# A change to a kernel

A Trainium2 kernel in Tile. Each change is traced through the code before it is run; then its result is given, and at the end why.

## The reference

~~~python
import numpy as np
import jax
import jax.numpy as jnp
def _softmax(x, axis=-1):
    return jax.nn.softmax(x, axis=axis)
def _gelu(x):
    return jax.nn.gelu(x, approximate=True)
def _silu(x):
    return jax.nn.silu(x)
def _sigmoid(x):
    return jax.nn.sigmoid(x)
def _layernorm(x, axis=-1, eps=1e-05):
    m = jnp.mean(x, axis=axis, keepdims=True)
    v = jnp.var(x, axis=axis, keepdims=True)
    return (x - m) / jnp.sqrt(v + eps)
def _scatter_add(tgt, idx, src, axis=0):
    return tgt.at[idx].add(src)
def _segment_sum(src, seg, n):
    return jax.ops.segment_sum(src, seg, n)
kernel_name = 'mk_seq_preln_d1_jaxref_r8_dd3721'
def setup_inputs(seed: int=0):
    np.random.seed(seed)
    _w = jnp.asarray
    def _L0_attn_setup():
        import jax, jax.numpy as jnp
        import numpy as np
        B, L, D_IN, D_OUT, H, WIN = (1, 256, 128, 128, 16, 64)
        D_H = D_OUT // H
        key = jax.random.key(seed)
        ks = jax.random.split(key, 5)
        s = 0.02
        return {'x': jax.random.normal(ks[0], (B, L, D_IN), dtype=jnp.float32), 'Wq': jax.random.normal(ks[1], (D_IN, D_OUT), dtype=jnp.float32) * s, 'Wk': jax.random.normal(ks[2], (D_IN, D_OUT), dtype=jnp.float32) * s, 'Wv': jax.random.normal(ks[3], (D_IN, D_OUT), dtype=jnp.float32) * s, 'Wo': jax.random.normal(ks[4], (D_OUT, D_IN), dtype=jnp.float32) * s}
    _L0_attn_in = _L0_attn_setup()
    def _L0_ffn_setup():
        import jax, jax.numpy as jnp
        import numpy as np
        TOP_K = 2
        CAPACITY_FACTOR = 1.0
        key = jax.random.key(seed)
        ks = jax.random.split(key, 4)
        sl, bs, hs, ffn, E = (256, 8, 128, 512, 8)
        x = jax.random.normal(ks[0], (sl, bs, hs), dtype=jnp.float32)
        w_router = jax.random.normal(ks[1], (hs, E), dtype=jnp.float32) * 0.02
        w1 = jax.random.normal(ks[2], (E, hs, ffn), dtype=jnp.float32) * 0.02
        w2 = jax.random.normal(ks[3], (E, ffn, hs), dtype=jnp.float32) * 0.02
        bias = jnp.zeros((1, 1, hs), dtype=jnp.float32)
        return {'x': x, 'w_router': w_router, 'w1': w1, 'w2': w2, 'bias': bias}
    _L0_ffn_in = _L0_ffn_setup()
    _d = {'L0_attn_x': _L0_attn_in['x'], 'L0_attn_Wq': _L0_attn_in['Wq'], 'L0_attn_Wk': _L0_attn_in['Wk'], 'L0_attn_Wv': _L0_attn_in['Wv'], 'L0_attn_Wo': _L0_attn_in['Wo'], 'L0_ffn_w_router': _L0_ffn_in['w_router'], 'L0_ffn_w1': _L0_ffn_in['w1'], 'L0_ffn_w2': _L0_ffn_in['w2'], 'L0_ffn_bias': _L0_ffn_in['bias']}
    _x0 = _d['L0_attn_x']
    _d['L0_attn_x'] = jax.random.normal(jax.random.fold_in(jax.random.key(seed), 1), (8, 1024, 128), dtype=_x0.dtype)
    del _x0
    return _d
def reference(L0_attn_x, L0_attn_Wq, L0_attn_Wk, L0_attn_Wv, L0_attn_Wo, L0_ffn_w_router, L0_ffn_w1, L0_ffn_w2, L0_ffn_bias):
    def _L0_attn_ref(x, Wq, Wk, Wv, Wo):
        import jax, jax.numpy as jnp
        import numpy as np
        B, L, D_IN, D_OUT, H, WIN = (1, 256, 128, 128, 16, 64)
        D_H = D_OUT // H
        Bx, Lx, _ = x.shape
        W = min(WIN, Lx)
        scale = D_H ** (-0.5)
        def split_heads(t):
            return t.reshape(Bx, Lx, H, D_H).transpose(0, 2, 1, 3)
        q = split_heads(x @ Wq)
        k = split_heads(x @ Wk)
        v = split_heads(x @ Wv)
        offsets = jnp.arange(W) - (W - 1)
        idx = jnp.arange(Lx)[:, None] + offsets[None, :]
        invalid = idx < 0
        idx = jnp.clip(idx, 0, Lx - 1)
        k_win = jnp.take(k, idx, axis=2)
        v_win = jnp.take(v, idx, axis=2)
        scores = jnp.einsum('bhld,bhlwd->bhlw', q, k_win) * scale
        scores = jnp.where(invalid[None, None, :, :], -jnp.inf, scores)
        attn = jax.nn.softmax(scores, axis=-1)
        ctx = jnp.einsum('bhlw,bhlwd->bhld', attn, v_win)
        ctx = ctx.transpose(0, 2, 1, 3).reshape(Bx, Lx, D_OUT)
        return ctx @ Wo
    def _L0_ffn_ref(x, w_router, w1, w2, bias):
        import jax, jax.numpy as jnp
        import numpy as np
        TOP_K = 2
        CAPACITY_FACTOR = 1.0
        sl, bs, hs = x.shape
        E = w_router.shape[1]
        xf = x.reshape(-1, hs)
        T = xf.shape[0]
        capacity = int(CAPACITY_FACTOR * TOP_K * T / E)
        scores = jax.nn.softmax(xf @ w_router, axis=-1)
        expert_weights, top_experts = jax.lax.top_k(scores, TOP_K)
        flat_e = top_experts.reshape(-1)
        flat_w = expert_weights.reshape(-1)
        N = flat_e.shape[0]
        order = jnp.argsort(flat_e, stable=True)
        bin_ids = flat_e[order]
        tpe = jnp.zeros((E,), jnp.int32).at[flat_e].add(1)
        starts = jnp.cumsum(tpe) - tpe
        offsets = jnp.arange(N) - starts[bin_ids]
        valid = offsets < capacity
        slot = jnp.where(valid, bin_ids * capacity + offsets, E * capacity)
        src = order // TOP_K
        xb = jnp.zeros((E * capacity + 1, hs), x.dtype).at[slot].set(xf[src])
        xb = xb[:-1].reshape(E, capacity, hs)
        h = jax.nn.gelu(jnp.einsum('ech,ehf->ecf', xb, w1))
        y = jnp.einsum('ecf,efh->ech', h, w2).reshape(E * capacity, hs)
        yv = jnp.where(valid[:, None], y[jnp.minimum(slot, E * capacity - 1)], 0.0)
        out = jnp.zeros((T, hs), x.dtype).at[src].add(flat_w[order][:, None] * yv)
        return out.reshape(sl, bs, hs) + bias
    x = L0_attn_x
    x = x + _L0_attn_ref(_layernorm(x, axis=-1), L0_attn_Wq, L0_attn_Wk, L0_attn_Wv, L0_attn_Wo)
    x = x + _L0_ffn_ref(_layernorm(x, axis=-1), L0_ffn_w_router, L0_ffn_w1, L0_ffn_w2, L0_ffn_bias)
    return x
_drawn_inputs = setup_inputs
def setup_inputs(seed=0):
    import zlib
    import numpy as np
    out = dict(_drawn_inputs(seed))
    spreads = {'L0_ffn_bias': (0.0, 0.1)}
    factors = {'L0_attn_Wq': 8.0,
     'L0_attn_Wk': 8.0,
     'L0_attn_Wv': 8.0,
     'L0_attn_Wo': 7.971,
     'L0_ffn_w_router': 5.303,
     'L0_ffn_w1': 4.756,
     'L0_ffn_w2': 4.689}
    for name, (base, spread) in spreads.items():
        noise = np.random.default_rng([zlib.crc32(name.encode()), seed]).standard_normal(out[name].shape)
        drawn = base * np.exp(spread * noise) if base else spread * noise
        out[name] = jnp.asarray(drawn.astype(out[name].dtype))
    for name, factor in factors.items():
        out[name] = (out[name] * factor).astype(out[name].dtype)
    return out
~~~

## The kernel

This version passes the check below. Parts that the changes do not touch are left out, as marked.

~~~python
from collections import defaultdict, deque
from contextlib import ExitStack
import concourse.bass as bass
import concourse.tile as tile
from concourse import mybir
from concourse.masks import make_identity
from concourse._compat import with_exitstack
F32 = mybir.dt.float32
BF16 = mybir.dt.bfloat16
I32 = mybir.dt.int32
AF = mybir.ActivationFunctionType
ALU = mybir.AluOpType
AX = mybir.AxisListType
PSUM = bass.MemoryType.PSUM
DRAM = bass.MemoryType.DRAM
P = 128
D = 128
H = 16
DH = D // H
WIN = 64
E = 8
TOP_K = 2
FFN = 512
W = D + 4
EPS = 1e-5
NEG = -1.0e30
NQ = 4
# ... lines 28 to 31 left out
def bc(ap, n):
    return ap.unsqueeze(2).to_broadcast([ap.shape[0], ap.shape[1], n])
def bc_mid(ap, n):
    return ap.unsqueeze(1).to_broadcast([ap.shape[0], n, ap.shape[1]])
@with_exitstack
def kernel_body(
# ... lines 38 to 48 left out
    out: bass.AP,
):
    nc = tc.nc
    B, L, _ = x.shape
    NJ = L // P
    NT = B * NJ
    T = B * L
    CAP = TOP_K * T // E
    NSLOT = E * CAP
    NS = CAP // P
    NW = 2 * NJ
    LP = L + WIN
    HALF = L // 2
    KB = WIN + 32
    SCALE = DH ** -0.5
    const = ctx.enter_context(tc.tile_pool(name="const", bufs=1))
    big = ctx.enter_context(tc.tile_pool(name="big", bufs=1))
    wpool = ctx.enter_context(tc.tile_pool(name="wpool", bufs=2))
    dram = ctx.enter_context(tc.tile_pool(name="dram", bufs=1, space=DRAM))
    xb = dram.tile([NSLOT, W], F32, tag="xb", name="xb")
    acc = dram.tile([T + CAP, D], F32, tag="acc", name="acc")
    def apart(put, group):
        tc.declare_no_dep(put.ins, group=group, reason="no two of them write one row")
        tc.add_to_no_dep_group(group, put.ins)
    def after(ins, of):
        tc.add_manual_dep(
            ins, of.name,
            mybir.DependencyInfo(mybir.DependencyClass.Sync, mybir.DependencyReason.DATA),
            reason="a transfer in step with the tiles",
        )
    def load_w(e):
        w1_sb = wpool.tile([P, FFN], F32, tag="w1", name=f"w1_{e}")
        w2_sb = wpool.tile([P, FFN // P, D], F32, tag="w2", name=f"w2_{e}")
        nc.sync.dma_start(out=w1_sb, in_=w1[e])
        nc.sync.dma_start(out=w2_sb, in_=w2[e].rearrange("(c p) d -> p c d", p=P))
        return w1_sb, w2_sb
    ident = const.tile([P, P], F32, tag="ident", name="ident")
    spare = const.tile([P, NS], F32, tag="spare", name="spare")
    with ExitStack() as ph:
        c1 = ph.enter_context(tc.tile_pool(name="c1", bufs=1))
        xr = ph.enter_context(tc.tile_pool(name="xr", bufs=5))
        a1 = ph.enter_context(tc.tile_pool(name="a1", bufs=1))
        a2 = ph.enter_context(tc.tile_pool(name="a2", bufs=2))
        a3 = ph.enter_context(tc.tile_pool(name="a3", bufs=3))
        ps_u = ph.enter_context(tc.tile_pool(name="ps_u", bufs=3, space=PSUM))
# ... lines 94 to 106 stand in the diff
        wo_sb = c1.tile([P, D + E], F32, tag="wo", name="wo_sb")
        wr_sb = c1.tile([P, E], F32, tag="wr", name="wr_sb")
        bias_sb = c1.tile([P, D], F32, tag="bias", name="bias_sb")
        for t_sb, t_in in (
            (wq_in, wq), (wk_in, wk), (wv_sb[:, 0:D], wv), (wo_sb[:, 0:D], wo),
            (wr_sb, w_router),
        ):
            nc.scalar.dma_start(out=t_sb, in_=t_in)
# ... lines 115 to 120 stand in the diff
        mt_32 = m32[:, KB : KB + 2 * P].rearrange("p (a k) -> p a k", a=2)
        mtf_32 = m32[:, KB + 2 * P : KB + 4 * P].rearrange("p (a k) -> p a k", a=2)
        pad_32 = m32[:, KB + 4 * P :]
        nc.gpsimd.memset(m32, 0.0)
        def select(t, cmp, base, pattern, mult):
            nc.gpsimd.affine_select(
                out=t, in_=t, compare_op=cmp, fill=NEG, base=base,
                pattern=pattern, channel_multiplier=mult,
# ... lines 129 to 135 left out
        select(pad_32, ALU.is_ge, -WIN, [[1, KB]], 32)
        i32s = c1.tile([P, 32], F32, tag="i32s", name="i32s")
        nc.vector.tensor_reduce(
            out=i32s, in_=ident.rearrange("p (g q) -> p q g", g=4), axis=AX.X, op=ALU.add
        )
        i32 = c1.tile([P, 8, 32], BF16, tag="i32", name="i32")
# ... lines 142 to 152 stand in the diff
        nc.vector.tensor_copy(padq, bc(i32s[:, 0:4], 32))
        ms = c1.tile([P, 4, KB], BF16, tag="ms", name="ms")
        mt = c1.tile([P, 2, 2, P], BF16, tag="mt", name="mt")
        padk = c1.tile([P, 4, KB], BF16, tag="padk", name="padk")
        def masks():
# ... lines 158 to 164 left out
            nc.vector.tensor_copy(ms, bc_mid(mall[:, 0:KB], 4))
# ... lines 166 to 168 left out
            nc.vector.tensor_copy(padk, bc_mid(mall[:, KB + 4 * P : 2 * KB + 4 * P], 4))
        wq_sb = c1.tile([P, D], F32, tag="wq", name="wq_sb")
        wk_sb = c1.tile([P, D], F32, tag="wk", name="wk_sb")
        def permute():
            for t_sb, t_in in ((wq_sb, wq_in), (wk_sb, wk_in)):
                nc.scalar.copy(
                    t_sb.rearrange("p (g d r) -> p g d r", g=NQ, r=4),
                    t_in.rearrange("p (g r d) -> p g d r", g=NQ, r=4),
                )
        lt = c1.tile([P, P], F32, tag="lt", name="lt")
        ones = c1.tile([P, P], F32, tag="ones", name="ones")
        nc.gpsimd.memset(ones, 1.0)
# ... lines 181 to 187 stand in the diff
        taken = [c1.tile([P, E], F32, tag=f"taken{i}", name=f"taken{i}") for i in range(2)]
        def late_constants():
            nc.gpsimd.memset(lt, 0.0)
            nc.gpsimd.affine_select(
                out=lt, in_=lt, compare_op=ALU.is_gt, fill=-1.0, base=0,
                pattern=[[1, P]], channel_multiplier=-1,
            )
            for e in range(E):
                nc.gpsimd.memset(rev[:, e : e + 1], float(E - e))
                nc.gpsimd.memset(taken[0][:, e : e + 1], float(e * CAP))
                nc.gpsimd.memset(limit[:, e : e + 1], float((e + 1) * CAP))
            for n, t in go_on.items():
                nc.gpsimd.memset(t, 1.0)
                nc.gpsimd.memset(t[:, 0::n], 0.0)
            tok_i = c1.tile([P, NT], I32, tag="toki", name="tok_i")
            nc.gpsimd.iota(tok_i, pattern=[[P, NT]], base=0, channel_multiplier=1)
            nc.gpsimd.tensor_copy(tok, tok_i)
            nc.gpsimd.memset(zeros, 0.0)
# ... lines 206 to 212 stand in the diff
            nc.tensor.transpose(pw[:, 1, :], wo_sb[:, 0:D], ident)
            wc = wv_sb[:, D:]
            nc.vector.tensor_scalar(wc, pw[:, 0, 0:E], -1.0 / D, None, ALU.mult)
            nc.vector.tensor_tensor(wc, wc, wr_sb, ALU.add)
            woT = a1.tile([P, D], F32, tag="ln_sq", name="woT")
            nc.vector.tensor_copy(woT, pw[:, 1, :])
# ... lines 219 to 245 stand in the diff
        nc.gpsimd.memset(qbd_b[1], 0.0)
        for i in range(2):
            nc.gpsimd.memset(mx_b[i], 0.0)
        class Norm:
            def __init__(self, n, name):
                self.n, self.name = n, name
                self.nm, self.v, self.r, self.nmr = (
                    a2.tile([P, n], F32, tag=f"ln_{k}{n}", name=f"{k}_{name}")
# ... lines 254 to 257 left out
            def root(self, on):
                v, y = self.v, self.r
                h, t = (
                    a2.tile([P, self.n], F32, tag=f"ln_{k}{self.n}", name=f"{k}_{self.name}")
                    for k in ("h", "t")
                )
                nc.vector.tensor_scalar(v, v, 1.0 / D, EPS, ALU.mult, ALU.add)
                yi = y.bitcast(I32)
                nc.vector.tensor_scalar(yi, v.bitcast(I32), 1, None, ALU.logical_shift_right)
                nc.vector.tensor_scalar(yi, yi, -1, 0x5F3759DF, ALU.mult, ALU.add)
                on.tensor_scalar(h, v, -0.5, None, ALU.mult)
                for _ in range(3):
                    on.tensor_tensor(t, y, y, ALU.mult)
                    on.tensor_tensor(t, t, h, ALU.mult)
                    if on is nc.vector:
                        on.scalar_tensor_tensor(y, t, 1.5, y, op0=ALU.add, op1=ALU.mult)
                    else:
                        on.tensor_scalar(t, t, 1.5, None, ALU.add)
                        on.tensor_tensor(y, t, y, ALU.mult)
            def rooted(self):
                nc.vector.tensor_tensor(self.nmr, self.nm, self.r, ALU.mult)
        class Cols:
# ... lines 280 to 294 left out
            def apply(self, rows, out, tiles):
                for j in tiles:
                    nc.scalar.activation(
                        out[:, j], rows[:, j], AF.Identity, bias=self.nmr[:, j : j + 1],
                        scale=self.r[:, j : j + 1],
# ... lines 300 to 303 left out
        xns, qts, ctxs, stds, logits_x = {}, {}, {}, {}, {}
# ... lines 305 to 307 left out
        def turn(b, i):
            pt = ps_t.tile([P, 4, P], F32, tag="pt", name=f"tp_x{b}_{i}")
            for k in range(4):
                nc.tensor.transpose(pt[:, k, :], xns[b][:, 4 * i + k, :], ident)
            nc.vector.tensor_copy(
                xnt_b[b % 2][:, WIN + i * HALF : WIN + (i + 1) * HALF],
                pt.rearrange("p k t -> p (k t)"),
            )
        def queries(b, i):
            if i == 0:
                qts[b] = a2.tile([P, L], F32, tag="qt", name=f"qt_{b}")
            pq = ps_t.tile([P, 512], F32, tag="pt", name=f"pq_{b}_{i}")
# ... lines 320 to 323 left out
            nc.vector.tensor_scalar(
                qts[b][:, i * HALF : (i + 1) * HALF], pq, SCALE, None, ALU.mult
            )
        def keys(b, i):
            pcols = slice(WIN + i * HALF, WIN + (i + 1) * HALF)
            pk = ps_t.tile([P, 512], F32, tag="pt", name=f"pk_{b}_{i}")
            nc.tensor.matmul(pk, lhsT=wk_sb, rhs=xnt_b[b % 2][:, pcols], start=True, stop=True)
            nc.vector.tensor_copy(kt_b[b % 2][:, pcols], pk)
        def values(b, i):
            t0, m = 3 * i, min(3, NJ - 3 * i)
            pv = ps_t.tile([P, 3, D + E], F32, tag="pt", name=f"pv_{b}_{i}")[:, 0:m]
            for k in range(m):
                w0 = WIN + (t0 + k) * P
                nc.tensor.matmul(
                    pv[:, k, :], lhsT=xnt_b[b % 2][:, w0 : w0 + P], rhs=wv_sb,
                    start=True, stop=True,
                )
            if i == 0:
                logits_x[b] = a3.tile([P, NJ, E], F32, tag="lgx", name=f"lgx_{b}")
            nc.vector.tensor_tensor(
                logits_x[b][:, t0 : t0 + m], pv[:, :, D:], bc(stds[b][:, t0 : t0 + m], E),
                ALU.mult,
            )
            for k in range(m):
                own = vbd[:, 2 * (t0 + k) + 1]
# ... lines 349 to 357 stand in the diff
            nc.sync.dma_start(out=wins[64:P, 2 * t0 : 2 * (t0 + m) - 1 : 2], in_=wins[0:64, own])
            up = m if t0 + m < NJ else m - 1
            nc.sync.dma_start(
                out=wins[0:64, 2 * t0 + 2 : 2 * (t0 + up) + 1 : 2],
                in_=wins[64:P, 2 * t0 + 1 : 2 * (t0 + up) : 2],
            )
        def spread(b, i):
            qt, kt, qbd, kbd = qts[b], kt_b[b % 2], qbd_b[i], kbd_b[i]
            for r in range(4):
                nc.sync.dma_start(
                    out=qbd[r::4, r, :], in_=qt[r::4, i * HALF : (i + 1) * HALF]
                )
                nc.sync.dma_start(
                    out=kbd[r::4, r, :], in_=kt[r::4, i * HALF : (i + 1) * HALF + WIN]
# ... lines 372 to 379 stand in the diff
            units = [
                ps_u.tile([P, 2, 512], F32, tag="u", name=f"s_{b}_{j}_{u}") for u in range(2)
            ]
            def place(g, qs):
                return units[g // 2][qs, g % 2, 0 : 4 * KB].rearrange("p (r k) -> p r k", r=4)
            for g in range(NQ):
                nc.tensor.matmul(
                    place(g, slice(0, P)),
                    lhsT=i32[quad(g), 0:4, :].rearrange("p n q -> p (n q)"), rhs=ms[quad(g)],
                    start=True, stop=False, skip_group_check=True, tile_position=(32 * g, 0),
                )
            if j == 0:
                for g in range(NQ):
                    nc.tensor.matmul(
                        place(g, slice(0, P)),
                        lhsT=padq[quad(g)].rearrange("p n q -> p (n q)"), rhs=padk[quad(g)],
                        start=False, stop=False, skip_group_check=True,
                        tile_position=(32 * g, 0),
                    )
            for blk in range(4):
                for g in range(NQ):
                    q0 = j * P + 32 * blk
                    nc.tensor.matmul(
                        place(g, slice(32 * blk, 32 * (blk + 1))),
                        lhsT=qt[quad(g), q0 : q0 + 32],
                        rhs=kbd[quad(g), :, c0 + 32 * blk : c0 + 32 * blk + KB],
                        start=False, stop=True, skip_group_check=True,
                        tile_position=(32 * g, 32 * blk),
# ... lines 408 to 428 stand in the diff
            pr = a2.tile([P, NQ, 2, 4, 64], F32, tag="pr", name=f"pr_{b}_{j}")
            units = [
                ps_u.tile([P, 2, 2, 4, 64], F32, tag="u", name=f"t_{b}_{j}_{u}")
                for u in range(2)
            ]
            for hq in range(2):
                for g in range(NQ):
                    to = units[g // 2][:, g % 2, :, :, 32 * hq : 32 * (hq + 1)]
                    if j:
                        nc.tensor.matmul(
                            to, lhsT=mt[quad(g), 0, hq, :],
                            rhs=i32[quad(g)].rearrange("p (w r) q -> p w r q", w=2),
                            start=hq == 0, stop=False, skip_group_check=True,
                            tile_position=(32 * g, 0),
                        )
                        continue
                    for w in range(2):
                        nc.tensor.matmul(
                            to[:, w], lhsT=mt[quad(g), 1 - w, hq, :], rhs=i32[quad(g), 0:4],
                            start=hq == 0 and w == 0, stop=False, skip_group_check=True,
                            tile_position=(32 * g, 0),
                        )
            for w in range(2):
                q0 = j * P + 64 * w
                c0 = q0 % HALF
                for g in range(NQ):
                    nc.tensor.matmul(
                        units[g // 2][:, g % 2, w], lhsT=kt[quad(g), q0 : q0 + P],
                        rhs=qbd[quad(g), :, c0 : c0 + 64],
                        start=False, stop=False, skip_group_check=True,
# ... lines 459 to 495 stand in the diff
            def __init__(self, b, j0, j1, norm, alone=False):
                self.b, self.j0, self.n, self.alone = b, j0, j1 - j0, alone
                self.name = f"{b}_{j0}"
                self.rows = xrow[b][:, j0:j1]
                self.norm = norm
                self.lg = self.small("lg", E)
            def small(self, tag, *shape, dtype=F32):
                name = f"{tag}_{self.name}"
                if self.alone:
                    return a1.tile(
                        [P, self.n, *shape], dtype, tag=f"{tag}_{self.j0}", name=name
                    )
                if (tag, self.b) not in whole:
                    whole[tag, self.b] = (a3 if tag == "xn2" else a2).tile(
                        [P, NJ, *shape], dtype, tag=tag, name=name
                    )
                return whole[tag, self.b][:, self.j0 : self.j0 + self.n]
            def out(self, i, m):
                po = ps_t.tile([P, 3, D + E], F32, tag="pt", name=f"po_{self.name}_{i}")[:, 0:m]
                for k in range(m):
                    t0 = (self.j0 + i + k) * P
                    nc.tensor.matmul(
                        po[:, k, :], lhsT=ctxs[self.b][:, t0 : t0 + P], rhs=wo_sb,
                        start=True, stop=True,
                    )
                rows = self.rows[:, i : i + m]
                nc.vector.tensor_tensor(rows, po[:, :, 0:D], rows, ALU.add)
                nc.vector.tensor_tensor(
                    self.lg[:, i : i + m], po[:, :, D:],
                    logits_x[self.b][:, self.j0 + i : self.j0 + i + m], ALU.add,
                )
            def mean(self):
                self.norm.mean(self.rows)
            def squares(self, tiles):
                self.norm.squares(self.rows, tiles)
            def apply(self, tiles):
                if tiles[0] == 0:
# ... lines 533 to 544 stand in the diff
                nc.vector.tensor_tensor(self.pe, self.lg, bc(self.norm.r, E), ALU.mult)
                nc.vector.tensor_reduce(out=self.lmx, in_=self.pe, axis=AX.X, op=ALU.max)
                nc.vector.tensor_tensor(self.pe, self.pe, bc(self.lmx, E), ALU.subtract)
                nc.scalar.activation(self.pe, self.pe, AF.Exp)
            def choose(self, k):
                n, pe, xe2 = self.n, self.pe, self.xe2
                if k == 0:
                    t0 = self.b * NJ + self.j0
                    nc.gpsimd.tensor_copy(xe2[:, :, D + 3], tok[:, t0 : t0 + n])
                    nc.vector.tensor_reduce(out=self.lsum, in_=pe, axis=AX.X, op=ALU.add)
                    nc.vector.reciprocal(self.lsum, self.lsum)
                    nc.vector.tensor_tensor(pe, pe, bc(self.lsum, E), ALU.mult)
                    self.hot = [self.small("oh0", E), self.small("oh1", E)]
                top = xe2[:, :, D + k]
                nc.vector.tensor_reduce(out=top, in_=pe, axis=AX.X, op=ALU.max)
                rk = self.small(f"rk{k}", E)
                nc.vector.tensor_tensor(rk, pe, bc(top, E), ALU.is_equal)
                nc.vector.tensor_tensor(rk, rk, bc_mid(rev, n), ALU.mult)
                r1 = xe2[:, :, D + 2] if k == 0 else self.small("r1")
                nc.vector.tensor_reduce(out=r1, in_=rk, axis=AX.X, op=ALU.max)
                oh = self.hot[k]
                nc.vector.tensor_tensor(oh, rk, bc(r1, E), ALU.is_equal)
                if k == 0:
                    nc.vector.scalar_tensor_tensor(
                        pe, oh, -2.0, pe, op0=ALU.mult, op1=ALU.add
                    )
                else:
                    self.both = self.small("both", E)
                    nc.vector.tensor_tensor(self.both, self.hot[0], self.hot[1], ALU.add)
            def count(self):
                self.pc = ps_t.tile([P, 2, NJ * E], F32, tag="pt", name=f"pc_{self.name}")
                both = self.both.rearrange("p j e -> p e j")
                for i, by in enumerate((lt, ones)):
                    nc.tensor.matmul(
                        self.pc[:, i, 0 : self.n * E].rearrange("p (e j) -> p e j", e=E),
                        lhsT=by, rhs=both, start=True, stop=True,
                    )
            def place(self):
                n = self.n
                later, total = (self.pc[:, i, 0 : n * E] for i in range(2))
                now, then = (taken[(Piece.counted + i) % 2] for i in range(2))
                Piece.counted += 1
                upto = a2.tile([P, E * n], F32, tag=f"upto{n}", name=f"upto_{self.name}")
                nc.vector.tensor_tensor_scan(upto, go_on[n], total, 0.0, ALU.mult, ALU.add)
                pos = self.small("pos", E)
                later, upto = (t.rearrange("p (e j) -> p e j", e=E) for t in (later, upto))
                nc.vector.tensor_tensor(pos.rearrange("p j e -> p e j"), later, upto, ALU.add)
                nc.vector.tensor_tensor(then, now, upto[:, :, n - 1], ALU.add)
                nc.vector.tensor_tensor(pos, pos, bc_mid(now, n), ALU.add)
                over = self.small("over", E)
                nc.vector.tensor_tensor(over, pos, bc_mid(limit, n), ALU.is_ge)
                nc.vector.scalar_tensor_tensor(
                    pos, over, float(4 * NSLOT), pos, op0=ALU.mult, op1=ALU.add
                )
                self.pos = pos
            def slots(self):
                slots = []
                for k in range(TOP_K):
                    nc.vector.tensor_tensor(self.hot[k], self.hot[k], self.pos, ALU.mult)
                    sl = self.small(f"sl{k}")
                    nc.vector.tensor_reduce(out=sl, in_=self.hot[k], axis=AX.X, op=ALU.add)
                    si = self.small(f"si{k}", dtype=I32)
                    nc.vector.tensor_copy(si, sl)
                    slots.append(si)
# ... lines 609 to 615 stand in the diff
                ins = nc.gpsimd.indirect_dma_start(
                    out=xb[:, :],
                    out_offset=bass.IndirectOffsetOnAxis(ap=slot, axis=0),
                    in_=row,
                    in_offset=None,
                    bounds_check=NSLOT - 1,
                    oob_is_err=False,
                )
                apart(ins, "xb")
                if behind is not None:
                    after(ins.ins, behind.ins)
        plan = defaultdict(list)
        def at(b, j, call, *args):
            plan[b * NJ + j].append((call, args))
        firsts, seconds = {}, {}
        def first_norm(b, name):
            start_row(b)
            firsts[b] = Norm(NJ, name).cols(0, NJ)
        def pair_norm(b):
            start_row(b + 3)
            both = Norm(2 * NJ, f"p{b}")
            firsts[b + 3] = both.cols(NJ, NJ)
            seconds[b] = [both.cols(0, NJ)]
        def begin(b, j0, j1, alone=False):
            norm = seconds[b].pop() if j1 - j0 == NJ else Norm(j1 - j0, f"f{b}_{j0}").cols(
                0, j1 - j0
            )
            seconds[b, j0] = Piece(b, j0, j1, norm, alone)
        def of(b, j0, what, *args):
            getattr(seconds[b, j0], what)(*args)
        def mean_first(b):
            firsts[b].mean(xrow[b])
        def squares_first(b, tiles):
            firsts[b].squares(xrow[b], tiles)
# ... lines 650 to 725 left out
        def half(b, j0, *steps):
# ... lines 727 to 792 left out
        for i in range(2):
            n0 = Norm(4, f"a0_{i}").cols(0, 4)
            halves.append((n0, xrow[0][:, 4 * i : 4 * i + 4], xns[0][:, 4 * i : 4 * i + 4]))
        def half_norm(i, stage):
            n0, rows, out_ = halves[i]
            if stage == 0:
                n0.mean(rows)
                n0.squares(rows, FOUR[0])
            else:
                n0.norm.root(nc.vector)
                n0.norm.rooted()
                n0.apply(rows, out_, FOUR[0])
# ... lines 805 to 817 left out
        for half_vbd in (vbd[:, 0:NJ], vbd[:, NJ:]):
            after(nc.gpsimd.memset(half_vbd, 0.0).ins, normed.ins)
        late_constants()
        load_x(2)
        tiles = [(b, j) for b in range(B) for j in range(NJ)]
        scores(0, 0)
# ... lines 824 to 844 stand in the diff
            if todo is not None:
                attend(*todo)
            pr, mxt, done = probs(b, j, mxt, ahead)
            todo = (b, j, pr)
# ... lines 849 to 855 stand in the diff
    NG = CAP // 512
    NC = FFN // P
    with ExitStack() as ph:
        f2 = ph.enter_context(tc.tile_pool(name="f2", bufs=2))
        f3 = ph.enter_context(tc.tile_pool(name="f3", bufs=3))
        f4 = ph.enter_context(tc.tile_pool(name="f4", bufs=8))
        ps_tr = ph.enter_context(tc.tile_pool(name="ps_tr", bufs=2, space=PSUM))
        ps_h = ph.enter_context(tc.tile_pool(name="ps_h", bufs=4, space=PSUM))
        ps_y = ph.enter_context(tc.tile_pool(name="ps_y", bufs=2, space=PSUM))
        ws, xes, gates, dests = {}, {}, {}, {}
# ... lines 866 to 874 stand in the diff
            gt = f4.tile([P, NS], F32, tag="gt", name=f"gt_{e}")
            first = f2.tile([P, NS], F32, tag="first", name=f"first_{e}")
            dest = f4.tile([P, NS], I32, tag="dest", name=f"dest_{e}")
            nc.vector.tensor_scalar(first, r0, float(E - e), None, ALU.is_equal)
            nc.vector.tensor_tensor(gt, g0, g1, ALU.subtract)
            nc.vector.tensor_tensor(gt, gt, first, ALU.mult)
            nc.vector.tensor_tensor(gt, gt, g1, ALU.add)
            nc.vector.tensor_tensor(dest, tk, spare, ALU.min)
            gates[e], dests[e] = gt, dest
        def stage_t(e, g):
            pt = ps_tr.tile([P, 4, P], F32, tag="tr", name=f"xt_{e}_{g}")
            for k in range(4):
                nc.tensor.transpose(pt[:, k, :], xes[e][:, 4 * g + k, 0:D], ident)
            xt = f3.tile([P, 512], F32, tag="xt", name=f"xts_{e}_{g}")
            nc.vector.tensor_copy(xt, pt.rearrange("p k t -> p (k t)"))
            return xt
        def stage_h(e, g, xt):
            hT = f3.tile([P, NC, 512], F32, tag="hT", name=f"hT_{e}_{g}")
            for c in range(NC):
                hp = ps_h.tile([P, 512], F32, tag="h", name=f"hp_{e}_{g}_{c}")
# ... lines 895 to 899 left out
        def stage_y(e, g, hT):
            yp = ps_y.tile([P, 4, D], F32, tag="y", name=f"yp_{e}_{g}")
# ... lines 902 to 907 left out
            ye = f4.tile([P, 4, D], F32, tag="ye", name=f"ye_{e}_{g}")
            nc.vector.tensor_tensor(ye, yp, bc(gates[e][:, 4 * g : 4 * g + 4], D), ALU.mult)
            for k in range(4):
                n = 4 * g + k
                put = nc.gpsimd.indirect_dma_start(
                    out=acc[:, :],
                    out_offset=bass.IndirectOffsetOnAxis(ap=dests[e][:, n : n + 1], axis=0),
                    in_=ye[:, k, :],
                    in_offset=None,
                    bounds_check=T + CAP - 1,
                    oob_is_err=True,
                    compute_op=ALU.add,
# ... lines 920 to 936 left out
        step = T // 8
        for i in range(8):
            rows = slice(i * step, (i + 1) * step)
# ... lines 940 to 949 left out
def kernel(**inputs):
# ... lines 951 to 957 left out
    for name in _INS:
        a = _np.ascontiguousarray(inputs[name])
        arrays[f"in_{name}_dram"] = a
        args.append(nc.dram_tensor(f"in_{name}_dram", a.shape, _mybir.dt.from_np(a.dtype), kind="ExternalInput").ap())
    for i, (shape, dtype) in enumerate(_OUTS):
        dt = _mybir.dt.from_np(_np.dtype(dtype))
        args.append(nc.dram_tensor(f"out_{i}_dram", shape, dt, kind="ExternalOutput").ap())
# ... lines 965 to 969 left out
~~~

## The check

Each version is built for the chip and then run in the instruction-level simulator with its race detector on. The run must end, and the outputs must be finite and agree with the reference within bounds. A version can fail by a data race, a semaphore race, a deadlock, NaN or inf, wrong values, a read of memory that it has not written, or a refusal by the build. The simulator fills memory that was never written with NaN and refuses most reads of bytes that still belong to an earlier tile. Tile gives a tile its slot at its first write; tiles of one tag take their slots in the order in which the code first writes them, while other ready work may be reordered; a deadlock over slots is found when the kernel is built.

## Change 1, to the kernel above

~~~diff
--- before.py
+++ after.py
@@ -94,13 +94,14 @@
         ps_t = ph.enter_context(tc.tile_pool(name="ps_t", bufs=2, space=PSUM))
         ph.enter_context(tc.manual_schedule(engines={PE_, DVE_, ACT_, POOL_}))
         xrow = {}
-        def load_x(b):
+        def load_x(b, part=slice(0, 8)):
             if b < B:
-                xrow[b] = xr.tile([P, NJ, D], F32, tag="x", name=f"x_{b}")
+                if b not in xrow:
+                    xrow[b] = xr.tile([P, NJ, D], F32, tag="x", name=f"x_{b}")
                 x_b = x[b].rearrange("(j p) d -> p j d", p=P)
-                for half in (slice(0, 4), slice(4, 8)) if b == 0 else (slice(0, 8),):
-                    nc.sync.dma_start(out=xrow[b][:, half], in_=x_b[:, half])
-        load_x(0)
+                nc.sync.dma_start(out=xrow[b][:, part], in_=x_b[:, part])
+        load_x(0, slice(0, 4))
+        load_x(0, slice(4, 8))
         wq_in = c1.tile([P, D], F32, tag="wqi", name="wq_in")
         wk_in = c1.tile([P, D], F32, tag="wki", name="wk_in")
         wv_sb = c1.tile([P, D + E], F32, tag="wv", name="wv_sb")
@@ -115,6 +116,8 @@
         nc.scalar.dma_start(
             out=bias_sb, in_=bias.rearrange("a b d -> (a b) d").to_broadcast([P, D])
         )
+        nothing = c1.tile([P, 1], F32, tag="nothing", name="nothing")
+        nc.vector.memset(nothing, 0.0)
         make_identity(nc, ident)
         m32 = c1.tile([32, 4 * P + 2 * KB], F32, tag="m32", name="m32")
         ms_32 = m32[:, 0:KB]
@@ -142,11 +145,14 @@
         nc.vector.tensor_copy(i32, bc_mid(i32s, 8))
         i32f = c1.tile([32, 4, 32], F32, tag="i32f", name="i32f")
         nc.vector.tensor_copy(i32f, bc_mid(i32s[0:32], 4))
-        selr = c1.tile([P, 4], F32, tag="selr", name="selr")
-        nc.vector.tensor_tensor(selr, i32s[:, 0:4], i32s[:, 4:8], ALU.add)
-        nc.vector.tensor_tensor(selr, selr, i32s[:, 8:12], ALU.add)
-        sel = c1.tile([P, 4, P], BF16, tag="sel", name="sel")
-        nc.vector.tensor_scalar(sel, bc(selr, P), -1.0, None, ALU.mult)
+        less = c1.tile([P, P], BF16, tag="less", name="less")
+        nc.vector.memset(less, -1.0)
+        even, odd = (c1.tile([P, 1], F32, tag=t, name=t) for t in ("even", "odd"))
+        nc.vector.tensor_reduce(
+            out=even, in_=ident.rearrange("p (a s d) -> p s a d", s=2, d=DH)[:, 0],
+            axis=AX.XY, op=ALU.add,
+        )
+        nc.vector.tensor_scalar(odd, even, -1.0, 1.0, ALU.mult, ALU.add)
         ident_b = c1.tile([P, P], BF16, tag="identb", name="ident_b")
         nc.vector.tensor_copy(ident_b, ident)
         padq = c1.tile([P, 4, 32], BF16, tag="padq", name="padq")
@@ -181,7 +187,8 @@
         rev = c1.tile([P, E], F32, tag="rev", name="rev")
         limit = c1.tile([P, E], F32, tag="limit", name="limit")
         tok = c1.tile([P, NT], F32, tag="tok", name="tok")
-        zeros = c1.tile([P, W], F32, tag="zeros", name="zeros")
+        zeros = c1.tile([P, 4, W], F32, tag="zeros", name="zeros")
+        zeros_d = c1.tile([P, 4, D], F32, tag="zerosd", name="zeros_d")
         go_on = {
             n: c1.tile([P, E * n], F32, tag=f"goon{n}", name=f"go_on{n}") for n in (2, 4, 8)
         }
@@ -206,7 +213,8 @@
             slot_i = c1.tile([P, NS], I32, tag="sloti", name="slot_i")
             nc.gpsimd.iota(slot_i, pattern=[[1, NS]], base=T, channel_multiplier=NS)
             nc.gpsimd.tensor_copy(spare, slot_i)
-            nc.gpsimd.memset(zeros[:, W - 1 :], float(4 * T))
+            nc.gpsimd.memset(zeros[:, :, W - 1 :], float(4 * T))
+            nc.gpsimd.memset(zeros_d, 0.0)
         def router_weights():
             pw = ps_t.tile([P, 2, P], F32, tag="pt", name="pw_mean")
             nc.tensor.matmul(pw[:, 0, 0:E], lhsT=ones, rhs=wr_sb, start=True, stop=True)
@@ -219,27 +227,35 @@
             pw2 = ps_t.tile([P, E], F32, tag="pt", name="pw_out")
             nc.tensor.matmul(pw2, lhsT=woT, rhs=wc, start=True, stop=True)
             nc.vector.tensor_copy(wo_sb[:, D:], pw2)
-        def clear_xb(e):
-            nc.scalar.dma_start(
-                out=xb[e * CAP : (e + 1) * CAP, :].rearrange("(p n) d -> p n d", p=P),
-                in_=bc_mid(zeros, NS),
-            )
+        def clears():
+            def runs(rows, zero):
+                n = rows.shape[0] // P
+                to = rows.rearrange("(p n) d -> p (n d)", p=P).rearrange(
+                    "p (m k) -> p m k", m=n // 4
+                )
+                nc.scalar.dma_start(
+                    out=to, in_=bc_mid(zero.rearrange("p n d -> p (n d)"), n // 4)
+                )
+            half = CAP // 2
+            for i in range(2 * E):
+                runs(xb[i * half : (i + 1) * half, :], zeros)
+                yield
+            runs(acc[T:, :], zeros_d)
+            yield
         kt_b, kbd_b, qbd_b, xnt_b, mx_b = [], [], [], [], []
         for i in range(2):
             xnt_b.append(a1.tile([P, LP], F32, tag=f"xnt{i}", name=f"xnt{i}"))
             kt_b.append(a1.tile([P, LP], F32, tag=f"kt{i}", name=f"kt{i}"))
             kbd_b.append(a1.tile([P, 4, HALF + WIN], F32, tag=f"kbd{i}", name=f"kbd{i}"))
             qbd_b.append(a1.tile([P, 4, HALF], F32, tag=f"qbd{i}", name=f"qbd{i}"))
-            mx_b.append(a1.tile([P, NQ, 32], F32, tag=f"mx{i}", name=f"mx{i}"))
+            mx_b.append(a1.tile([P, 4, NQ, 32], F32, tag=f"mx{i}", name=f"mx{i}"))
             nc.gpsimd.memset(xnt_b[i][:, 0:WIN], 0.0)
             nc.gpsimd.memset(kt_b[i][:, 0:WIN], 0.0)
-        vbd = a1.tile([P, NW, NQ, 4, 32], F32, tag="vbd", name="vbd")
-        obd = a1.tile([P, 4, 32], F32, tag="obd", name="obd")
+        vbd = a1.tile([P, NW, NQ, 2, 32], F32, tag="vbd", name="vbd")
+        obd = a1.tile([P, 2, 32], F32, tag="obd", name="obd")
         nc.gpsimd.memset(obd, 0.0)
-        for r in range(4):
-            nc.gpsimd.memset(obd[:, r, DH * r : DH * (r + 1)], 1.0)
-        nothing = c1.tile([P, 1], F32, tag="nothing", name="nothing")
-        nc.vector.memset(nothing, 0.0)
+        for r in range(2):
+            nc.gpsimd.memset(obd[:, r, 16 * r : 16 * (r + 1)], 1.0)
         def clear(t):
             flat = t.rearrange("p r k -> p (r k)")
             nc.scalar.copy(flat, nothing.to_broadcast([P, flat.shape[1]]))
@@ -349,9 +365,9 @@
                 nc.scalar.copy(
                     bass.AP(
                         tensor=own.tensor, offset=own.offset,
-                        ap=[list(own.ap[0]), [P, NQ], [32 + DH, 4], [1, DH]],
+                        ap=[list(own.ap[0]), [64, NQ], [32 + 16, 2], [1, 16]],
                     ),
-                    pv[:, k, 0:D].rearrange("p (g r d) -> p g r d", g=NQ, r=4),
+                    pv[:, k, 0:D].rearrange("p (g r d) -> p g r d", g=NQ, r=2),
                 )
             wins = vbd.rearrange("p w g r c -> p w (g r c)")
             own = slice(2 * t0 + 1, 2 * (t0 + m), 2)
@@ -372,8 +388,19 @@
                 )
         def quad(g):
             return slice(32 * g, 32 * (g + 1))
-        def upper(mx):
-            return mx.rearrange("p g c -> p (g c)").bitcast(BF16)[:, 1::2]
+        def part_of(mx, k):
+            step = NQ * 32 + 1
+            return bass.AP(
+                tensor=mx.tensor, offset=mx.offset + 4 * k,
+                ap=[list(mx.ap[0]), [32, NQ], [step, 4]],
+            )
+        def top_of(mx, k):
+            words = mx.rearrange("p r g c -> p (r g c)").bitcast(BF16)
+            step = NQ * 32 + 1
+            return bass.AP(
+                tensor=words.tensor, offset=words.offset + 8 * k + 1,
+                ap=[list(words.ap[0]), [64, NQ], [2 * step, 4]],
+            )
         def scores(b, j):
             c0 = (j % 4) * P
             qt, kbd, mx = qts[b], kbd_b[j // 4], mx_b[j % 2]
@@ -408,21 +435,23 @@
                     )
             for u in range(2):
                 nc.vector.tensor_reduce(
-                    out=mx[:, 2 * u : 2 * u + 2, 0:4],
+                    out=part_of(mx, 0)[:, 2 * u : 2 * u + 2],
                     in_=units[u][:, :, 0 : 4 * KB].rearrange("p g (r k) -> p g r k", r=4),
                     axis=AX.X, op=ALU.max,
                 )
-            top = upper(mx).rearrange("p (g c) -> p g c", g=NQ)
             for k in range(2):
-                part = slice(4 * k, 4 * k + 4)
                 nc.vector.tensor_tensor(
-                    mx[:, :, 4 * k + 4 : 4 * k + 8], mx[:, :, part], top[:, :, part], ALU.subtract
+                    part_of(mx, k + 1), part_of(mx, k), top_of(mx, k), ALU.subtract
                 )
         def turn_max(b, j):
-            pm = ps_t.tile([P, P], BF16, tag="pt", name=f"pm_{b}_{j}")
-            nc.tensor.transpose(pm, upper(mx_b[j % 2]), ident_b)
-            mxt = a2.tile([P, 2, 64], BF16, tag="mxt", name=f"mxt_{b}_{j}")
-            nc.scalar.copy(mxt.rearrange("p w q -> p (w q)"), pm)
+            pm = ps_t.tile([P, 4, P], BF16, tag="pt", name=f"pm_{b}_{j}")
+            for r in range(4):
+                tops = mx_b[j % 2][:, r].rearrange("p g c -> p (g c)").bitcast(BF16)[:, 1::2]
+                nc.tensor.transpose(pm[:, r, :], tops, ident_b)
+            mxt = a2.tile([P, 4, 2, 64], BF16, tag="mxt", name=f"mxt_{b}_{j}")
+            nc.scalar.copy(
+                mxt.rearrange("p r w q -> p (r w q)"), pm.rearrange("p r q -> p (r q)")
+            )
             return mxt
         def probs(b, j, mxt, ahead):
             kt, qbd = kt_b[b % 2], qbd_b[j // 4]
@@ -459,37 +488,42 @@
                         tile_position=(32 * g, 0),
                     )
             mxt_ahead = turn_max(*ahead) if ahead else None
-            for r in range(4):
-                for g in range(NQ):
-                    done = nc.tensor.matmul(
-                        units[g // 2][:, g % 2, :, r, :], lhsT=sel[quad(g), r, :],
-                        rhs=mxt[quad(g)], start=False, stop=True, skip_group_check=True,
-                        tile_position=(32 * g, 0),
-                    )
+            for g in range(NQ):
+                done = nc.tensor.matmul(
+                    units[g // 2][:, g % 2], lhsT=less[quad(g)],
+                    rhs=mxt[quad(g)].rearrange("p r w q -> p w r q"), start=False, stop=True,
+                    skip_group_check=True, tile_position=(32 * g, 0),
+                )
             for u in range(2):
                 nc.scalar.activation(pr[:, 2 * u : 2 * u + 2], units[u], AF.Exp)
             return pr, mxt_ahead, done
         def attend(b, j, pr):
-            av = ps_t.tile([P, 2, P], F32, tag="pt", name=f"av_{b}_{j}")
+            av = ps_t.tile([P, 2, 2, 2, 64], F32, tag="pt", name=f"av_{b}_{j}")
             for w in range(2):
-                for r in range(4):
+                for k in range(2):
                     for g in range(NQ):
                         nc.tensor.matmul(
-                            av[quad(g), 0, 64 * w : 64 * (w + 1)],
-                            lhsT=vbd[:, 2 * j + w, g, r, :], rhs=pr[:, g, w, r, :],
-                            start=r == 0, stop=r == 3,
+                            av[quad(g), 0, w], lhsT=vbd[:, 2 * j + w, g, k, :],
+                            rhs=pr[:, g, w, 2 * k : 2 * k + 2, :], start=k == 0, stop=k == 1,
                             skip_group_check=True, tile_position=(0, 32 * g),
                         )
-            for r in range(4):
+            for k in range(2):
                 for g in range(NQ):
-                    nc.tensor.matmul(
-                        av[quad(g), 1, :], lhsT=obd[:, r, :], rhs=pr[:, g, :, r, :],
-                        start=r == 0, stop=r == 3,
+                    last = nc.tensor.matmul(
+                        av[quad(g), 1], lhsT=obd[:, k, :], rhs=pr[:, g, :, 2 * k : 2 * k + 2, :],
+                        start=k == 0, stop=k == 1,
                         skip_group_check=True, tile_position=(0, 32 * g),
                     )
+            own = a2.tile([P, 2, 2, 64], F32, tag="own", name=f"own_{b}_{j}")
+            nc.scalar.activation(own, av[:, :, :, 0], AF.Copy, scale=even)
+            nc.vector.scalar_tensor_tensor(
+                own, av[:, :, :, 1], odd, own, op0=ALU.mult, op1=ALU.add
+            )
             rd = a3.tile([P, P], F32, tag="rd", name=f"rd_{b}_{j}")
-            nc.vector.reciprocal(rd, av[:, 1])
-            nc.vector.tensor_tensor(ctxs[b][:, j * P : (j + 1) * P], av[:, 0], rd, ALU.mult)
+            num, den = (own[:, i].rearrange("p w q -> p (w q)") for i in range(2))
+            nc.vector.reciprocal(rd, den)
+            nc.vector.tensor_tensor(ctxs[b][:, j * P : (j + 1) * P], num, rd, ALU.mult)
+            return last
         whole, puts = {}, deque()
         class Piece:
             counted = 0
@@ -533,12 +567,12 @@
                     self.xe2 = self.small("xn2", W)
                 self.norm.apply(self.rows, self.xe2[:, :, 0:D], tiles)
             def keep(self):
-                t0 = self.b * L + self.j0 * P
-                nc.gpsimd.tensor_tensor(self.rows, self.rows, bc_mid(bias_sb, self.n), ALU.add)
-                nc.sync.dma_start(
-                    out=acc[t0 : t0 + self.n * P, :].rearrange("(j p) d -> p j d", p=P),
-                    in_=self.rows,
-                )
+                for j in range(0, self.n, 2):
+                    t0, rows = self.b * L + (self.j0 + j) * P, self.rows[:, j : j + 2]
+                    nc.gpsimd.tensor_tensor(rows, rows, bc_mid(bias_sb, 2), ALU.add)
+                    nc.sync.dma_start(
+                        out=acc[t0 : t0 + 2 * P, :].rearrange("(j p) d -> p j d", p=P), in_=rows
+                    )
             def softmax(self):
                 n = self.n
                 self.lmx, self.pe, self.lsum = self.small("lmx"), self.lg, self.small("lsum")
@@ -609,7 +643,9 @@
                 for j in range(self.n):
                     for k in range(TOP_K):
                         puts.append((self.xe2[:, j, :], slots[k][:, j : j + 1]))
+        at_last = None
         def put(n, behind=None):
+            behind = behind or at_last
             while n and puts:
                 n -= 1
                 row, slot = puts.popleft()
@@ -824,21 +860,16 @@
         turn(0, 1)
         values(0, 0)
         mxt = turn_max(0, 0)
+        clearing = clears()
         todo = None
         for i, (b, j) in enumerate(tiles):
             if j == 0:
                 ctxs[b] = a2.tile([P, L], F32, tag="ctx", name=f"ctx_{b}")
                 spread(b, 1) if b else None
-            if j == 2:
-                load_x(b + 3)
-            if b == 0 and j:
-                clear_xb(j - 1)
-            if b == 0 and j == NJ - 1:
-                clear_xb(j)
-                nc.scalar.dma_start(
-                    out=acc[T:, :].rearrange("(p n) d -> p n d", p=P),
-                    in_=bc_mid(zeros[:, 0:D], NS),
-                )
+            if 2 <= j < 6:
+                load_x(b + 3, slice(2 * j - 4, 2 * j - 2))
+            for _ in range(1 if 0 < i < 14 else 2):
+                next(clearing, None)
             ahead = tiles[i + 1] if i + 1 < len(tiles) else None
             if ahead:
                 scores(*ahead)
@@ -849,7 +880,7 @@
             put(3 if b >= 5 else 2, done)
             for call, args in plan[i]:
                 call(*args)
-        attend(*todo)
+        at_last = attend(*todo)
         while ends:
             ends = [e for e in ends if go(e, 1)]
         put(len(puts))
@@ -866,9 +897,10 @@
         def load_e(e):
             ws[e] = load_w(e)
             xe = f2.tile([P, NS, W], F32, tag="xe", name=f"xe_{e}")
-            nc.sync.dma_start(
-                out=xe, in_=xb[e * CAP : (e + 1) * CAP, :].rearrange("(p n) d -> p n d", p=P)
-            )
+            xb_e = xb[e * CAP : (e + 1) * CAP, :].rearrange("(p n) d -> p n d", p=P)
+            step = 4 if e == 0 else NS
+            for n in range(0, NS, step):
+                nc.sync.dma_start(out=xe[:, n : n + step], in_=xb_e[:, n : n + step])
             xes[e] = xe
         def route_e(e):
             g0, g1, r0, tk = (xes[e][:, :, D + i] for i in range(4))
~~~

### Trace

1. Diff in order.
- `load_x` loads x by part. `nothing` moves earlier. `selr`/`sel` give way to `less`, `even` and `odd`.
- `zeros` becomes [P,4,W], `zeros_d` [P,4,D] is new, and `clears()` is a generator.
- `mx_b` grows to [P,4,NQ,32]. `vbd` and `obd` shrink from four blocks to two, and the `values` copy follows.
- `part_of` and `top_of` are hand-built patterns. `turn_max` makes four transposes, and `probs` makes one subtracting matmul per g.
- `attend` gets a five-dim `av` and a new `own`. `keep` goes two tiles at a time, `put` falls back to `at_last`, the loop paces loads and clears, and `load_e` splits its load for e=0.

2. Loads. For b+3, j=2,3,4,5 gives slices 0:2, 2:4, 4:6, 6:8, so all eight tiles are covered. The first write of x_{b+3} still stands at j=2, so the slot demand on the five-buffer `xr` falls at the same point. `pair_norm(b)` sets up the first norm of x_{b+3} in the norm that it shares with batch b's second norm. That norm needs attention output for tile (b,7), which comes after j=5. `load_x(2)` takes the default full slice.

3. Constants. `ident` viewed as "p (a s d)" with s=2, d=8 has a=8. Index 0 of s leaves [P,8,8], and the XY sum is 1 exactly where (p//8)%2 is 0. `odd` is -even+1. Both are written before any `attend`. `less` is [P,P] of -1, and `nothing` is written before `clear` can read it.

4. Clears, shapes. T=8192, CAP=2048, NS=16. Half an expert is 1024 rows, so n=8 and m=2: the target is [128,2,528], and the source `bc_mid` of 4*132=528 is [128,2,528]. For `acc[T:]`, n=16 and m=4 give [128,4,512] against 4*128=512. The sixteen halves cover 16384 rows. The last column of each of the four rows in `zeros` gets 4*T, and `late_constants` is called before the loop.

5. Clears, timing. There are 17 yields. i=0 takes 2, i=1..13 take 13 (total 15), and i=14 takes 2 (total 17). The old code was done at i=7. Could a scatter into `xb` precede a clear and be wiped? Batch 0's last `attend` runs at i=8, and output, norm, softmax, two choices, count, place and slots follow. Clears at i=14 precede that trip's `put(...)`. The plan that places `slots` is left out, so the first put cannot be dated exactly. No printed line puts it at or before i=13. This remains a risk. For puts coded after the clears, the group only lifts ordering between puts; a clear is not in it, so its write-after-write edge stays.

6. Maxima. `part_of(mx,k)` addresses 4k+32g+129r, which is mx[r,g,4k+r]. Its largest index is 8+96+387=491, below 512. The two subtractions write k=1 and k=2. In `top_of` the bf16 index is 8k+1+64g+258r = 2*(4k+32g+129r)+1, the high half of the same word, with a maximum for k=1 of 8+1+192+774=975, below 1024. The memset of `mx_b[i]` zeroes every other column, and j%2 reuse writes the same places. The `tensor_reduce` output [P,2,4] matches input [P,2,4,96] reduced on X.

7. `turn_max`: `pm` takes 4*128*2=1024 bytes, within a bank. Each transpose writes 128 unit-stride 2-byte elements at a 256-byte multiple. The Trainium skill's PSUM page says such pairs land at their own addresses and that a transpose overwrites, so four in one bank leave each other's data intact. `mxt` [P,4,2,64] takes 512 elements.

8. `probs`: out[key,w,r,q] = -sum over c of mxt[32g+c,r,w,q]. In plane r only columns r, 4+r and 8+r are nonzero, so head r's three parts are summed. The output is [P,2,4,64] = 512 fp32 = one bank. g=0..3 land in four different banks, so row tiles never share one. The bits were set by the earlier mask matmuls, so start=False adds. `done` is the g=3 matmul.

9. Values. The `own` AP 64g+48s+d with d<16 hits block 0 columns 0..15 and block 1 columns 16..31. The source view r=2, d=16 gives head pairs in order. Window copies flatten (g r c) to 256 on both sides, and the `vbd` memsets zero the rest.

10. `attend`: `av` is 2*2*2*64=512 fp32, one bank. For w=0, k=0 starts and k=1 adds. Would w=1's start spoil w=0? It clears bits, not data, as the skill's PSUM page says, and w=0 is finished. The same holds for `av[:,1]`. Column tiles use distinct quadrants. Row m in 16k..16k+15 holds the right head at s=(m//8)%2: `even` keeps s=0, and `odd` adds s=1. Denominators through `obd[:,k,:]` have the same layout. The cross products are finite, so multiplying them by 0 gives 0.

11. Operand legality. The DVE op has one PSUM input, `av[:,:,:,1]`, an SBUF `own` and a [P,1] scalar. ACT reads the PSUM bank first, and DVE waits on `own`, so the two reads of the bank are ordered. The ACTIVATE takes a [P,1] scale, which the skill's ScalarE page provides for. It does not say how the builder treats Copy with a pointer scale, and this stays a small doubt.

12. Banks: `ps_u` 3*2 and `ps_t` 2*1 give 8. SBUF: `vbd` drops from 32 KiB to 16 KiB and `sel` goes. Growth in `mx` (3 KiB), `zeros` and `zeros_d` (about 3.6 KiB), `mxt` (1.5 KiB) and `own` (2 KiB) is smaller.

13. `keep`: `go_on` admits sizes 2, 4 and 8, all even, so steps of 2 cover n. Ranges t0..t0+2P are disjoint. `put`'s fallback names an earlier PE instruction only after `at_last` is assigned, which makes no cycle. During the loop it is None, and `done` is passed. `load_e` for e=0 reads 0:4 to 12:16, all sixteen.

14. Weighing. No printed line yields a fault. The riskiest new access is the late clear of `xb`, finished at i=14 ahead of that trip's `put`, with its safety resting partly on the unseen plan. Next come the hand-built `top_of` pattern, closed by the index identity in step 6, and Copy with a pointer scale. The forecast is a pass.

Verdict before the run: it passes the check (chance of passing: 80 in 100).

### Result

The version passed the check.

## Why change 1 passed

A near version produced NaN or inf:

~~~text
NonfiniteError: xb_66 has 6336 nan elements, 2.34375%
~~~

From that version to this one (the hunks that bear on the fault; 2 others are left out):

~~~diff
--- before.py
+++ after.py
@@ -190,7 +188,10 @@
         limit = c1.tile([P, E], F32, tag="limit", name="limit")
         tok = c1.tile([P, NT], F32, tag="tok", name="tok")
+        zeros = c1.tile([P, 4, W], F32, tag="zeros", name="zeros")
+        zeros_d = c1.tile([P, 4, D], F32, tag="zerosd", name="zeros_d")
         go_on = {
             n: c1.tile([P, E * n], F32, tag=f"goon{n}", name=f"go_on{n}") for n in (2, 4, 8)
         }
+        taken = [c1.tile([P, E], F32, tag=f"taken{i}", name=f"taken{i}") for i in range(2)]
         def late_constants():
             nc.gpsimd.memset(lt, 0.0)
@@ -209,8 +210,10 @@
             nc.gpsimd.iota(tok_i, pattern=[[P, NT]], base=0, channel_multiplier=1)
             nc.gpsimd.tensor_copy(tok, tok_i)
+            nc.gpsimd.memset(zeros, 0.0)
             slot_i = c1.tile([P, NS], I32, tag="sloti", name="slot_i")
             nc.gpsimd.iota(slot_i, pattern=[[1, NS]], base=T, channel_multiplier=NS)
             nc.gpsimd.tensor_copy(spare, slot_i)
-            nc.gpsimd.tensor_scalar(place_of, spare, float(-T), None, ALU.add)
+            nc.gpsimd.memset(zeros[:, :, W - 1 :], float(4 * T))
+            nc.gpsimd.memset(zeros_d, 0.0)
         def router_weights():
             pw = ps_t.tile([P, 2, P], F32, tag="pt", name="pw_mean")
@@ -225,4 +228,19 @@
             nc.tensor.matmul(pw2, lhsT=woT, rhs=wc, start=True, stop=True)
             nc.vector.tensor_copy(wo_sb[:, D:], pw2)
+        def clears():
+            def runs(rows, zero):
+                n = rows.shape[0] // P
+                to = rows.rearrange("(p n) d -> p (n d)", p=P).rearrange(
+                    "p (m k) -> p m k", m=n // 4
+                )
+                nc.scalar.dma_start(
+                    out=to, in_=bc_mid(zero.rearrange("p n d -> p (n d)"), n // 4)
+                )
+            half = CAP // 2
+            for i in range(2 * E):
+                runs(xb[i * half : (i + 1) * half, :], zeros)
+                yield
+            runs(acc[T:, :], zeros_d)
+            yield
         kt_b, kbd_b, qbd_b, xnt_b, mx_b = [], [], [], [], []
         for i in range(2):
@@ -843,4 +861,5 @@
         values(0, 0)
         mxt = turn_max(0, 0)
+        clearing = clears()
         todo = None
         for i, (b, j) in enumerate(tiles):
@@ -850,4 +869,6 @@
             if 2 <= j < 6:
                 load_x(b + 3, slice(2 * j - 4, 2 * j - 2))
+            for _ in range(1 if 0 < i < 14 else 2):
+                next(clearing, None)
             ahead = tiles[i + 1] if i + 1 < len(tiles) else None
             if ahead:
@@ -888,17 +908,9 @@
             first = f2.tile([P, NS], F32, tag="first", name=f"first_{e}")
             dest = f4.tile([P, NS], I32, tag="dest", name=f"dest_{e}")
-            filled = f2.tile([P, NS], I32, tag="filled", name=f"filled_{e}")
-            row = f2.tile([P, NS], F32, tag="row", name=f"row_{e}")
             nc.vector.tensor_scalar(first, r0, float(E - e), None, ALU.is_equal)
             nc.vector.tensor_tensor(gt, g0, g1, ALU.subtract)
             nc.vector.tensor_tensor(gt, gt, first, ALU.mult)
             nc.vector.tensor_tensor(gt, gt, g1, ALU.add)
-            count = taken[counted % 2][:, e : e + 1]
-            nc.vector.tensor_scalar(
-                filled, place_of, float(e * CAP), count, ALU.add, ALU.is_lt
-            )
-            nc.vector.tensor_copy(row, spare)
-            nc.vector.copy_predicated(row, filled, tk)
-            nc.vector.tensor_copy(dest, row)
+            nc.vector.tensor_tensor(dest, tk, spare, ALU.min)
             gates[e], dests[e] = gt, dest
         def stage_t(e, g):
~~~

`load_e` reads every row of each expert's slice of `xb`, while the scatters write only slots that received a token. In an expert with fewer than CAP = 2048 assignments, the tail is written by nothing else. `clears` closes this: `for i in range(2 * E)` with `half = CAP // 2` covers 16 × 1024 = 16384 rows, the whole of NSLOT. `zeros` gives each row zeros and 4*T in its last column, so `tensor_tensor(dest, tk, spare, ALU.min)` sends empty slots to spare rows of `acc`, which the last yield clears.

The near version had no clears. It chose destinations by `copy_predicated` on a count, which protects only the destination; the features and gates were still loaded from unwritten rows. The message fits: 6336 / 132 = 48 rows, and 6336 / 0.0234375 = 270336 = 2048 × 132, one expert's slice. The expert is not named; likely it is one other than 0, since expert 0 is loaded in quarters of 67584 elements. The deciding rule, that unwritten memory holds NaN, is the stated rule of the check, and the message shows it applied.

The order also matters: all 17 yields are issued by i=14, before that trip's `put`, and a clear is outside the no-dependency group of the puts. The plan that dates the first put is left out.

On a chip. No chip run of this version is shown, and a pass in the simulator leaves that open.

The trace in hindsight. The forecast was right. Steps 4 and 5 decided it: the halves cover all 16384 rows and the 17 yields end at i=14. Step 13 adds that expert 0's split load still reads all sixteen rows per partition. The trace weighed only a clear wiping an earlier put; it never said that rows no token fills would otherwise be read unwritten, which is what the near run shows. Step 5 rested on the left-out plan, and the pass settles in the simulator that no put was lost there beyond the check's bounds. It also settles that the builder accepts `AF.Copy` with a pointer scale, the doubt of step 11.

To carry over. Where a scatter fills a DRAM buffer only partly and a later load reads it whole, check that an earlier write covers every row and is issued before the first scatter. Masking the destination index does not cover the data loaded from unfilled rows.
